# A change to a kernel

A Trainium2 kernel in raw Bass. Each change is traced through the code before it is run; then its result is given, and at the end why.

## The inputs

The reference program's inputs, by name, type and shape:

~~~text
x: float32 [8, 128, 512]
ctx_4096: float32 [8, 128, 512]
mask_BxSxS2_ff0: float32 [8, 128, 128]
L0_attn_w1: float32 [512, 512]
L0_attn_w2: float32 [512, 512]
L0_attn_b2: float32 [512]
L0_attn_sparse_mask: float32 [512, 512]
L0_xattn_wq: float32 [512, 4096]
L0_xattn_wk: float32 [512, 1024]
L0_xattn_wv: float32 [512, 1024]
L0_xattn_wo: float32 [4096, 512]
L0_ffn_w1q: float32 [1376, 128]
L0_ffn_a1: float32 [2, 512]
L0_ffn_b1: float32 [1376, 2]
L0_ffn_w3q: float32 [1376, 128]
L0_ffn_a3: float32 [2, 512]
L0_ffn_b3: float32 [1376, 2]
L0_ffn_w2q: float32 [512, 344]
L0_ffn_a2: float32 [2, 1376]
L0_ffn_b2: float32 [512, 2]
~~~

## The kernel

This version passes the check below. Parts that the changes do not touch are left out, as marked.

~~~python
from contextlib import ExitStack
import numpy as np
import concourse.bass as bass
from concourse import mybir
F32 = mybir.dt.float32
F32R = mybir.dt.float32r
ALU = mybir.AluOpType
ACT = mybir.ActivationFunctionType
AX = mybir.AxisListType
P = 128
B, S, D = 8, 128, 512
KC = D // P
TOK = B * S
HALF = TOK // 2
QH, KV, DK = 32, 8, 128
HG = QH // KV
FF = 1376
FQ = FF // 4
FT = (FQ + P - 1) // P
EPS = 1e-5
RANK = 2
LORA_SCALE = 0.5
STK = 96
LOWEST = -3.4e38
SLOTS = KV * B
TE = HG + 1
CH_A, CH_CTX = 8, 8
CH0 = CH_A + CH_CTX
CH_PAIR, CH_EVEN = 20, 11
NCH = CH0 + KV // 2 * CH_PAIR
WK, WQ = 0, 1
WV = WQ + HG
RING = 4
LAG = 3
FIRST, BODY = 2, 16
TURNS = 3
SPLIT_AT = [[[0], [1], [2], [3], [4, 5], [6, 7], [8], [9, 10]],
            [[0], [1], [2], [3], [4], [5], [6], [7, 8]]]
def first_chunk(g):
    return CH0 + CH_PAIR * (g // 2) + CH_EVEN * (g % 2)
def place_of(c):
    p, i = (c - CH0) // CH_PAIR, (c - CH0) % CH_PAIR
    g, i = (2 * p, i) if i < CH_EVEN else (2 * p + 1, i - CH_EVEN)
    if i < WV:
        return g, ("k", 0) if i == WK else ("q", i - WQ)
    if g % 2 == 0 and i < WV + 2:
        return g, ("v", i - WV)
    return g, ("o", i - WV - 2 * (g % 2 == 0))
def tiles_of(n):
    if n == -1:
        return list(range(TE)) + [TE, TE + 1]
    half = {3: (n + 5) // 4, 0: (n + 4) // 4, 1: (n + 3) // 4, 2: (n + 2) // 4}[n % 4]
    if half >= 2 * KV:
        return []
    return [TE * half + e for e in {3: [0, 1], 0: [2], 1: [3], 2: [4]}[n % 4]]
def chunks_of(n):
    if n >= SLOTS - B:
        return []
    g = n // B + 1
    return [first_chunk(g) + i for i in SPLIT_AT[g % 2][n % B]]
def decoder_block(nc, stream, x, mask, consts, spmask, b2, w1q, w3q, w2q, a_cols, bg_rows, bu_rows,
                  a2_cols, b2_rows, out):
    with ExitStack() as ctx:
        def sem(name):
            return ctx.enter_context(nc.semaphore(name))
        def sb(scope, name, shape, dt=F32):
            return scope.enter_context(nc.sbuf_tensor(name, shape, dt))
        ps = ctx.enter_context(nc.psum_tensor("ps", [P, 8, 512], F32))
# ... lines 69 to 158 left out
        g2_raw = sb(r3, "g2_raw", [P, FT, D])
        bd_raw = sb(r3, "bd_raw", [STK, D])
        gs_h = sb(r3, "gs_h", [P, FT, HALF], F32R)
        v_s = sb(r3, "v_s", [STK, HALF], F32R)
        g2_h = sb(r3, "g2_h", [P, FT, D], F32R)
        bd_s = sb(r3, "bd_s", [STK, D], F32R)
# ... lines 165 to 167 left out
        gsum = sb(r3, "gsum", [P, FT, HALF])
        lacc0 = sb(r3, "lacc0", [P, RANK + 1, HALF])
        sil = sb(r3, "sil", [P, 2, HALF])
        gate = sb(r3, "gate", [P, 2, HALF])
        prod = sb(r3, "prod", [P, HALF])
        g2_l = sb(r3, "g2_l", [P, FT, D], F32R)
# ... lines 174 to 177 left out
        lacc = [lacc0, lacc1]
# ... lines 179 to 199 left out
        womm, accd = sem("womm"), sem("accd")
        in_ff = [sem(f"in_ff{i}") for i in range(4)]
        a_hi, a_lo, g_hi, g_lo = sem("a_hi"), sem("a_lo"), sem("g_hi"), sem("g_lo")
        bs_hi, bg_lod, bu_lod = sem("bs_hi"), sem("bg_lod"), sem("bu_lod")
        g2_hi, g2_lo = sem("g2_hi"), sem("g2_lo")
        bd_hi, bd_lo, seld = sem("bd_hi"), sem("bd_lo"), sem("seld")
        t3, t3_hi, t3_lo, xsum = sem("t3"), sem("t3_hi"), sem("t3_lo"), sem("xsum")
        xs_hid, xs_lod = sem("xs_hid"), sem("xs_lod")
        umm, u_hid, u_lod = sem("umm"), sem("u_hid"), sem("u_lod")
        gu, sild, gated, gsd, gs_hid, gs_lod = (sem("gu"), sem("sild"), sem("gated"), sem("gsd"),
                                                sem("gs_hid"), sem("gs_lod"))
        l_dve, prodd, l_pool, l_sum = sem("l_dve"), sem("prodd"), sem("l_pool"), sem("l_sum")
        l_hid, l_lod, vm, v3_hi, v3_lo = (sem("l_hid"), sem("l_lod"), sem("vm"), sem("v3_hi"),
                                          sem("v3_lo"))
        down, outd, stored = sem("down"), sem("outd"), [sem(f"stored{i}") for i in range(4)]
        def three(pe, dst, a_hi, a_lo, b_hi, b_lo, first, last):
            pe.matmul(dst, a_hi, b_hi, start=first, stop=False)
            pe.matmul(dst, a_hi, b_lo, start=False, stop=False)
            return pe.matmul(dst, a_lo, b_hi, start=False, stop=last)
        def f(ap):
            return ap.bitcast(F32)
        def at(value, per_turn, turn):
            return value if turn is None else turn * per_turn + value
        def chunk_dst(c):
            if c < CH_A:
                return (w2_h, w2_l)[0][:, c // 2] if c % 2 else w1_h[:, c // 2], \
                    w2_l[:, c // 2] if c % 2 else w1_l[:, c // 2]
            if c < CH0:
                k, hf = (c - CH_A) // 2, (c - CH_A) % 2
# ... lines 229 to 233 left out
            if kind == "o":
                return wo_h[:, g % 2, i, :], wo_l[:, g % 2, i, :]
            pair = (wk_h[:], wk_l[:]) if kind == "k" else (wq_h[:, i], wq_l[:, i])
            return tuple(p.rearrange("p k c -> p (k c)") for p in pair)
        def chunk_src(c):
            src = stg[:, c % RING, :]
            if c >= CH0 and place_of(c)[1][0] == "v":
                return src.rearrange("p (k c) -> p k c", k=KC)
            return src
        def values_of(n):
            b = n % B
            return (vo_h[:, b, :], vo_l[:, b, :]) if n // B % 2 else (ve_h[:, b % 2, :], ve_l[:, b % 2, :])
        def makes_values(n):
            return n < SLOTS and n // B % 2 == 0
        def value_count(n):
            return B * (n // (2 * B)) + (n % B + 1 if n // B % 2 == 0 else B)
        turns_a = [(1, 0), (1, 1)]
        for b in range(B + LAG):
            turns_a += [(1, b + 2)] * (b + 2 < B) + [(2, b - LAG)] * (b >= LAG)
        place_a = {t: i for i, t in enumerate(turns_a)}
        early_tiles = {B - 1: [0], B: [1, 2], B + 1: [3, 4], B + 2: [5, 6]}
        PRE = 4
        def early_chunks(b):
            rest = CH0 + CH_EVEN - CH_A - PRE
            return range(CH_A + PRE + rest * b // (B + LAG), CH_A + PRE + rest * (b + 1) // (B + LAG))
        UPS = FT * 4
        TAIL = SLOTS - B + 2
        LATE = TAIL + 1
        t3_bank = [7, 2, 7, 2, 7, 7, 7, 7]
        down_bank = [4, 5, 7, 4, 5, 7, 4, 0]
        def up_of(i):
            t = i % UPS // 4
            return i // UPS, t, i % 4, min(P, FQ - t * P)
        loop_slots = range(FIRST, FIRST + BODY)
        tail_slots = range(FIRST + BODY * TURNS, SLOTS + 2)
        TPT, CPT, VPT = TE * BODY // 4, CH_PAIR, B
        block = ctx.enter_context(nc.Block())
        @block.sync
        def _(sp):
            def load_chunk(c, turn=None, src=None):
                if c >= RING:
                    if c - RING < CH_A:
                        sp.wait_ge(wlo, c - RING + 1)
                    else:
                        sp.wait_ge(chunk_lo, at(c - RING - CH_A + 1, RING, turn))
                sp.dma_start(stg[:, c % RING, :], stream[c] if src is None else src)\
                  .then_inc(in_stg[c % RING], 16)
            for c in range(RING):
                load_chunk(c)
            sp.dma_start(cst[:], consts).then_inc(in_cst, 16)
            for b in range(2):
                sp.dma_start(xres[:, b, :], x[b]).then_inc(in_x[b], 16)
# ... lines 286 to 300 left out
            sp.wait_ge(tile_mm, TE * 2 * KV)
            sp.wait_ge(vmm, SLOTS // 2)
            sp.wait_ge(chunk_lo, NCH - CH_A)
            sp.dma_start(a_raw[:], a_cols.rearrange("(k p) c -> p k c", p=P)).then_inc(in_ff[0], 16)
            sp.dma_start(g1_raw[:], w1q).then_inc(in_ff[0], 16)
            sp.dma_start(g3_raw[:], w3q).then_inc(in_ff[0], 16)
            sp.dma_start(bg_raw[:], bg_rows).then_inc(in_ff[1], 16)
            sp.dma_start(bu_raw[:], bu_rows).then_inc(in_ff[1], 16)
            sp.dma_start(a2c[:], a2_cols).then_inc(in_ff[3], 16)
            sp.wait_ge(womm, SLOTS - B)
            sp.dma_start(g2_raw[:, 0:FT - 1, :], w2q[0:(FT - 1) * P].rearrange("(t p) n -> p t n", p=P))\
              .then_inc(in_ff[2], 16)
            sp.dma_start(g2_raw[0:FQ - (FT - 1) * P, FT - 1, :], w2q[(FT - 1) * P:FQ]).then_inc(in_ff[2], 16)
            sp.dma_start(bd_raw[:], b2_rows).then_inc(in_ff[2], 16)
            for b in range(B):
                sp.wait_ge(outd, b + 1)
# ... lines 317 to 320 left out
        def _(pe):
# ... lines 322 to 330 left out
            def transpose_a(norm, b):
                i = place_a[norm, b]
                pe.wait_ge(xnd, i + 1)
                if i >= 2:
                    pe.wait_ge(tr_lo, i - 1)
                for k in range(KC):
                    mm = pe.transpose(ps[:, 4 + i % 2, k * P:(k + 1) * P],
                                      xn[:, i % 2, k * P:(k + 1) * P], ident)
                mm.then_inc(tr, 1)
# ... lines 340 to 382 left out
            def transpose_c(b):
                pe.wait_ge(xnd, len(turns_a) + b + 1)
                last = b if b > 4 else b - 1
                if last > 0:
                    pe.wait_ge(xsum, last)
                for k in range(KC):
                    mm = pe.transpose(ps[:, t3_bank[b], k * P:(k + 1) * P],
                                      xn3[:, b % 2, k * P:(k + 1) * P], ident)
                mm.then_inc(t3, 1)
            def slot(n, turn=None):
                b, g = n % B, n // B
                if n < SLOTS:
# ... lines 395 to 413 left out
                if n >= 2:
# ... lines 415 to 419 left out
                    for h in range(HG):
                        cols = slice(h * P, (h + 1) * P)
                        mm = three(pe, ps[:, 6, :], o_h[:, cols], o_l[:, cols],
                                   wo_h[:, (m // B) % 2, h, :], wo_l[:, (m // B) % 2, h, :],
                                   h == 0, h == HG - 1)
                    mm.then_inc(womm, 1)
                if makes_values(n):
                    pe.wait_ge(chunk_lo, at(first_chunk(g) + WV + 2 - CH_A, CPT, turn))
# ... lines 428 to 442 left out
            def lora_in(hf):
                pe.wait_ge(a_lo, 1)
                pe.wait_ge(t3_lo, 4 * hf + 4)
                for k in range(KC):
                    mm = three(pe, ps[0:STK, 3 + hf, :], a_h[:, k, :], a_l[:, k, :],
                               xc_h[:, k, :], xc_l[:, k, :], k == 0, k == KC - 1)
                mm.then_inc(umm, 1)
            def up(i):
                hf, t, j, rows = up_of(i)
                cols = slice(j * FQ + t * P, j * FQ + t * P + rows)
                toks = slice(hf * HALF, (hf + 1) * HALF)
                if i == 0:
                    pe.wait_ge(g_lo, 4)
                if i % UPS == 0:
                    pe.wait_ge(xs_lod, hf + 1)
                if i >= 2:
                    pe.wait_ge(gated, i - 1)
                halves = ((0, g1_h, g1_l, bg_s, bg_lod), (1, g3_h, g3_l, bu_s, bu_lod))
                for s, w_h, w_l, _, _ in halves:
                    three(pe, ps[0:rows, 2 * s + i % 2, :], w_h[:, cols], w_l[:, cols], xs_h[:, toks],
                          xs_l[:, toks], True, False)
                if i % UPS == 0:
                    pe.wait_ge(u_lod, hf + 1)
                for s, _, _, rows_s, parts in halves:
                    if i == 0:
                        pe.wait_ge(parts, 1)
                    mm = pe.matmul(ps[0:rows, 2 * s + i % 2, :], rows_s[:, cols], u_s[:, toks],
                                   start=False, stop=True)
                mm.then_inc(gu, 1)
            def lora_out(hf):
                pe.wait_ge(seld, 1)
                pe.wait_ge(l_lod, hf + 1)
                if hf == 1:
                    pe.wait_ge(v3_lo, 1)
                for r in range(RANK):
                    pe.matmul(ps[0:STK, 6, :], sel[:, r, :], lo_h[:, r, :], start=(r == 0), stop=False)
                    mm = pe.matmul(ps[0:STK, 6, :], sel[:, r, :], lo_l[:, r, :], start=False,
                                   stop=(r == RANK - 1))
                mm.then_inc(vm, 1)
            def down_rows(b, t):
                if t == 0:
                    if b == 0:
                        pe.wait_ge(g2_lo, 1)
                    if 3 <= b < B - 1:
                        pe.wait_ge(outd, b - 2)
                    if b == B - 1:
                        pe.wait_ge(gated, 2 * UPS - 1)
                pe.wait_ge(gs_lod, FT * (b // 4) + t + 1)
                rows = min(P, FQ - t * P)
                cols = slice((b % 4) * S, (b % 4 + 1) * S)
                three(pe, ps[:, down_bank[b], :], gs_h[0:rows, t, cols], gs_l[0:rows, t, cols],
                      g2_h[0:rows, t, :], g2_l[0:rows, t, :], t == 0, False)
            def down_lora(b):
                pe.wait_ge(bd_lo, 1)
                pe.wait_ge(v3_lo, b // 4 + 1)
                cols = slice((b % 4) * S, (b % 4 + 1) * S)
                pe.matmul(ps[:, down_bank[b], :], v_s[:, cols], bd_s[:], start=False, stop=True)\
                  .then_inc(down, 1)
            for n in range(FIRST):
# ... lines 502 to 504 left out
                    slot(n, turn)
            for n in tail_slots:
                slot(n)
                if n == SLOTS:
                    lora_in(0)
            up(0)
            up(1)
            transpose_c(B - 3)
            for i in range(2, UPS):
                up(i)
                if i == 3:
                    transpose_c(B - 2)
                if i == 5:
                    transpose_c(B - 1)
                if i == 7:
                    lora_in(1)
            for i in range(UPS, 2 * UPS):
                up(i)
                if i == UPS + 2:
                    lora_out(0)
                if i == UPS + 3:
                    for b in range(4):
                        for t in range(FT):
                            down_rows(b, t)
                        down_lora(b)
            for t in range(FT):
                for b in range(4, B):
                    down_rows(b, t)
            lora_out(1)
            for b in range(4, B):
                down_lora(b)
        @block.scalar
        def _(act):
            def chunk(c, turn=None):
                act.wait_ge(in_stg[c % RING], at(16 * (c // RING + 1), 16 * CPT // RING, turn))
                if c >= CH0:
                    g, (kind, i) = place_of(c)
                    if kind in "kq" and g >= 1:
                        e = 0 if kind == "k" else 1 + i
                        act.wait_ge(tile_mm, at(TE * (2 * g - 1) + e + 1, TPT, turn))
                    elif kind == "v" and g >= 2:
                        act.wait_ge(vmm, at(B * (g // 2), VPT, turn))
                    elif kind == "o" and g >= 2:
                        act.wait_ge(womm, at(B * (g - 1), BODY, turn))
                    elif kind == "o":
                        act.wait_ge(wprod, KC)
                act.copy(chunk_dst(c)[0], chunk_src(c)).then_inc(chunk_hi, 1)
            for c in range(CH_A):
                chunk(c)
            act.wait_ge(in_cst, 16)
            act.copy(ones[:], ones_raw).then_inc(ones_d, 1)
            act.wait_ge(in_b2, 16)
            act.wait_ge(ones_d, 1)
            act.copy(b2_s[:], b2_raw[:]).then_inc(b2_hi, 1)
            for m in range(KC):
                act.wait_ge(attd, m + 1)
                act.copy(at_h[:, m, :], atf[:, m, :]).then_inc(at_hid, 1)
            def split_a(norm, b):
                i = place_a[norm, b]
                act.wait_ge(tr, i + 1)
                act.copy(xT_h[:, :, b * S:(b + 1) * S],
                         ps[:, 4 + i % 2, :].rearrange("p (k t) -> p k t", k=KC)).then_inc(tr_hi, 1)
            split_a(1, 0)
# ... lines 568 to 582 left out
            def split_q(n, turn):
                act.wait_ge(rope_add, at(TE * (n // 4) + TE, TPT, turn))
                if n >= 1:
                    act.wait_ge(scored, at(n, BODY, turn))
                act.copy(qs_h[:], qr[:, (n // 4) % 2, :, (n % 4) * P:(n % 4 + 1) * P]).then_inc(q_hi, 1)
            def split_c(b):
                act.wait_ge(t3, b + 1)
                if b >= 4:
                    act.wait_ge(umm, 1)
                act.copy(xc_h[:, :, (b % 4) * S:(b % 4 + 1) * S],
                         ps[:, t3_bank[b], :].rearrange("p (k t) -> p k t", k=KC)).then_inc(t3_hi, 1)
            def split_p(m, turn):
                act.wait_ge(pT, at(m + 1, BODY, turn))
                if m >= 1:
                    act.wait_ge(pv, at(m, BODY, turn))
                act.copy(pT_h[:], ps[:, 4, :]).then_inc(pT_hid, 1)
            def slot(n, turn=None):
                if n >= 2:
                    m = n - 2
                    act.wait_ge(pv, at(m + 1, BODY, turn))
                    if m >= 1:
                        act.wait_ge(womm, at(m, BODY, turn))
                    act.copy(o_h[:], ps[:, 5, :]).then_inc(o_hid, 1)
                if TAIL + 3 <= n <= SLOTS:
                    split_c(n - TAIL - 3)
                if n + 1 < SLOTS:
                    split_q(n + 1, turn)
                if LATE <= n <= SLOTS:
                    split_p(n - 1, turn)
                if n < SLOTS:
                    act.wait_ge(maxed, at(n + 1, BODY, turn))
                    for h in range(HG):
# ... lines 615 to 622 left out
                if makes_values(n):
                    act.wait_ge(vmm, at(value_count(n), VPT, turn))
                    if n >= 2:
                        act.wait_ge(pv, at(n - 1, BODY, turn))
                    act.copy(values_of(n)[0], ps[:, 7, 0:P])
                    act.copy(values_of(n + B)[0], ps[:, 7, P:2 * P]).then_inc(v_hid, 1)
            def weights_hi(n):
                if n == TAIL + 2:
                    act.wait_ge(in_ff[0], 3 * 16)
                    act.copy(a_h[:], a_raw[:]).then_inc(a_hi, 1)
                    act.copy(g1_h[:], g1_raw[:]).then_inc(g_hi, 1)
                if n == TAIL + 3:
                    act.copy(g3_h[:], g3_raw[:]).then_inc(g_hi, 1)
                if n == TAIL + 4:
                    act.wait_ge(in_ff[1], 2 * 16)
                    act.copy(bg_s[:], bg_raw[:]).then_inc(bs_hi, 1)
                if n == TAIL + 5:
                    act.copy(bu_s[:], bu_raw[:]).then_inc(bs_hi, 1)
            def split_sum(hf):
                cols = slice(hf * HALF, (hf + 1) * HALF)
                act.wait_ge(xsum, 4 * hf + 4)
                act.copy(xs_h[:, cols], xs_f[:]).then_inc(xs_hid, 1)
                act.wait_ge(umm, hf + 1)
                act.mul(u_s[:, cols], ps[0:STK, 3 + hf, :], LORA_SCALE).then_inc(u_hid, 1)
            def silu(i):
                hf, t, j, rows = up_of(i)
                act.wait_ge(gu, i + 1)
                if i >= 2:
                    act.wait_ge(gated, i - 1)
                act.activation(sil[0:rows, i % 2, :], ps[0:rows, i % 2, :], ACT.Silu).then_inc(sild, 1)
            def weigh(i):
                hf, t, j, rows = up_of(i)
                act.wait_ge(gated, i + 1)
                if i % UPS == 1:
                    dst = lacc[hf][0:rows, RANK, :]
                else:
                    if i >= 5:
                        act.wait_ge(l_pool, i // 2 - 1 - hf)
                    dst = prod[0:rows, :]
                act.activation(dst, gate[0:rows, i % 2, :], ACT.Copy, scale=a2c[0:rows, t * 4 + j, 1:2])\
                   .then_inc(prodd, 1)
            def split_gs(hf, t):
                rows = min(P, FQ - t * P)
                act.wait_ge(gsd, (hf * FT + t + 1) * 3)
                if hf == 1:
                    act.wait_ge(down, 4)
                elif t == 0:
                    act.wait_ge(womm, SLOTS)
                act.copy(gs_h[0:rows, t, :], gsum[0:rows, t, :]).then_inc(gs_hid, 1)
            def split_lora(hf):
                act.wait_ge(l_sum, hf + 1)
                if hf == 1:
                    act.wait_ge(vm, 1)
                act.copy(lo_h[:], lacc[hf][:, 0:RANK, :]).then_inc(l_hid, 1)
            def split_v(hf):
                act.wait_ge(vm, hf + 1)
                if hf == 1:
                    act.wait_ge(down, 4)
                act.mul(v_s[:], ps[0:STK, 6, :], LORA_SCALE).then_inc(v3_hi, 1)
            split_q(0, None)
            for n in range(FIRST):
                slot(n)
            with act.Fori(0, TURNS) as turn:
                for n in loop_slots:
                    slot(n, turn)
            for n in tail_slots:
                slot(n)
                weights_hi(n)
            split_sum(0)
            split_c(4)
            act.wait_ge(in_ff[3], 16)
            for i in range(2 * UPS):
                silu(i)
                if i % 2 and i < 2 * UPS - 1:
                    weigh(i)
                if i == 1:
                    split_c(5)
                if i == 3:
                    split_c(6)
                if i == 5:
                    split_c(7)
                    act.wait_ge(womm, SLOTS)
                    act.wait_ge(in_ff[2], 3 * 16)
                    act.copy(g2_h[:, 0:FT - 1, :], g2_raw[:, 0:FT - 1, :])
                    act.copy(g2_h[0:FQ - (FT - 1) * P, FT - 1, :], g2_raw[0:FQ - (FT - 1) * P, FT - 1, :])\
                       .then_inc(g2_hi, 1)
                if i == 7:
                    split_sum(1)
                    act.copy(bd_s[:], bd_raw[:]).then_inc(bd_hi, 1)
                    act.copy(sel[:], sel_raw.rearrange("p (r c) -> p r c", r=RANK)).then_inc(seld, 1)
                if i % 4 == 0 and i:
                    split_gs((i // 4 - 1) // FT, (i // 4 - 1) % FT)
                if i == UPS + 1:
                    split_lora(0)
                if i == UPS + 3:
                    split_v(0)
            split_gs(1, FT - 1)
            split_lora(1)
            split_v(1)
        @block.vector
        def _(dve):
            def norm_stats(norm, b):
                i = norm * B + b
                if i >= 2:
                    dve.wait_ge(agg, i - 1)
                dve.bn_stats(stats[:, i % 2, :], xres[:, b, :]).then_inc(bns, 1)
                dve.wait_ge(bns, i + 1)
                dve.bn_aggr(mv[:, norm, b, :], stats[:, i % 2, :]).then_inc(agg, 1)
                dve.wait_ge(agg, i + 1)
                dve.tensor_scalar(vep[:, norm, b:b + 1], mv[:, norm, b, 1:2], EPS, None, ALU.add)\
                   .then_inc(vepd, 1)
            def apply_norm(dst, norm, b):
                return dve.tensor_scalar(dst, xres[:, b, :], mv[:, norm, b, 0:1],
                                         rstd[:, norm, b:b + 1], ALU.subtract, ALU.mult)
            def norm_a(norm, b):
                i = place_a[norm, b]
                dve.wait_ge(powd, b // 2 + 1 if norm == 1 else B // 2 + b + 1)
                if i >= 2:
                    dve.wait_ge(tr, i - 1)
                apply_norm(xn[:, i % 2, :], norm - 1, b).then_inc(xnd, 1)
            def split_a(norm, b):
                i = place_a[norm, b]
                cols = slice(b * S, (b + 1) * S)
                dve.wait_ge(tr_hi, i + 1)
                dve.tensor_tensor(xT_l[:, :, cols], ps[:, 4 + i % 2, :].rearrange("p (k t) -> p k t", k=KC),
                                  f(xT_h[:, :, cols]), ALU.subtract).then_inc(tr_lo, 1)
            for c in range(CH_A):
                dve.wait_ge(chunk_hi, c + 1)
                hi, lo = chunk_dst(c)
                dve.tensor_tensor(lo, stg[:, c % RING, :], f(hi), ALU.subtract).then_inc(wlo, 1)
                if c in (3, 4):
                    dve.wait_ge(in_x[c - 3], 16)
# ... lines 755 to 760 left out
            dve.wait_ge(b2_hi, 1)
            dve.tensor_tensor(b2_s[32:64, :], b2_raw[32:64, :], f(b2_s[32:64, :]), ALU.subtract)\
               .then_inc(b2_lo, 1)
            dve.wait_ge(in_spm, 16)
            for m in range(KC):
                dve.wait_ge(wprod, m + 1)
                dve.tensor_tensor(atf[:, m, :], ps[:, m, :], spm[:, m, :], ALU.mult).then_inc(attd, 1)
            for m in range(KC):
                dve.wait_ge(at_hid, m + 1)
                dve.tensor_tensor(at_l[:, m, :], atf[:, m, :], f(at_h[:, m, :]), ALU.subtract)\
                   .then_inc(at_lod, 1)
                if m == 1:
# ... lines 773 to 775 left out
            def rope(t, turn):
# ... lines 777 to 785 left out
                def table(lo, hi, tab):
                    return tab[lo:hi, :].rearrange("p (a s) -> p a s", a=1).to_broadcast([hi - lo, 4, S])
                dve.tensor_tensor(qr[:, half % 2, e, :].rearrange("p (b s) -> p b s", b=4), src,
                                  table(0, DK, cosT), ALU.mult)
                dve.tensor_tensor(dst[0:h], src[h:DK], table(h, DK, sinT), ALU.mult)
                dve.tensor_tensor(dst[h:DK], src[0:h], table(0, h, sinT), ALU.mult).then_inc(rope_mul, 1)
            for b in range(B + LAG):
                if b >= LAG:
# ... lines 794 to 813 left out
            def split_sum(hf):
                cols = slice(hf * HALF, (hf + 1) * HALF)
                dve.wait_ge(xs_hid, hf + 1)
                dve.tensor_tensor(xs_l[:, cols], xs_f[:], f(xs_h[:, cols]), ALU.subtract)\
                   .then_inc(xs_lod, 1)
                dve.wait_ge(u_hid, hf + 1)
                dve.scalar_tensor_tensor(out=u_s[32:64, cols], in0=ps[32:64, 3 + hf, :], scalar=LORA_SCALE,
                                         in1=f(u_s[32:64, cols]), op0=ALU.mult, op1=ALU.subtract)\
                   .then_inc(u_lod, 1)
            def split_p(m, turn):
                dve.wait_ge(pT_hid, at(m + 1, BODY, turn))
                dve.tensor_tensor(pT_l[:], ps[:, 4, :], f(pT_h[:]), ALU.subtract).then_inc(pT_lod, 1)
            def split_c(b):
                cols = slice((b % 4) * S, (b % 4 + 1) * S)
                dve.wait_ge(t3_hi, b + 1)
                dve.tensor_tensor(xc_l[:, :, cols], ps[:, t3_bank[b], :].rearrange("p (k t) -> p k t", k=KC),
                                  f(xc_h[:, :, cols]), ALU.subtract).then_inc(t3_lo, 1)
                if b == 4:
                    dve.wait_ge(xs_lod, 1)
                dve.tensor_reduce(xs_f[:, cols], ps[:, t3_bank[b], :].rearrange("p (k t) -> p t k", k=KC),
                                  AX.X, ALU.add).then_inc(xsum, 1)
            def slot(n, turn=None):
                b = n % B
                if n >= 2:
                    dve.wait_ge(o_hid, at(n - 1, BODY, turn))
                if n < SLOTS:
                    if n >= 2:
                        dve.wait_ge(pT, at(n - 1, BODY, turn))
                    dve.wait_ge(scored, at(n + 1, BODY, turn))
                if n >= 2:
                    dve.tensor_tensor(o_l[:], ps[:, 5, :], f(o_h[:]), ALU.subtract).then_inc(o_lod, 1)
                if n < SLOTS:
                    for h in range(HG):
                        last = dve.tensor_tensor_reduce(pr[:, n % 2, h, :], ps[:, n % 2, h * P:(h + 1) * P],
# ... lines 848 to 850 left out
                    dve.wait_ge(masked, at(n + 1, BODY, turn))
                    dve.tensor_scalar(nmx[:, n % 2, :], mx[:, n % 2, :], -1.0, None, ALU.mult)\
                       .then_inc(maxed, 1)
                if n == SLOTS + 1:
                    split_sum(0)
                if LATE <= n <= SLOTS:
                    split_p(n - 1, turn)
                if n >= TAIL + 3:
                    split_c(n - TAIL - 3)
                if n < SLOTS:
                    dve.wait_ge(expd, at(n + 1, BODY, turn))
                    if n >= 2:
# ... lines 863 to 868 left out
                if n >= 2:
                    m = n - 2
                    dve.wait_ge(womm, at(m + 1, BODY, turn))
                    if m >= B:
                        dve.wait_ge(accd, at(m - B + 1, BODY, turn))
# ... lines 874 to 877 left out
                        norm_stats(2, n - TAIL)
                if makes_values(n):
                    dve.wait_ge(v_hid, at(value_count(n), VPT, turn))
                    for i in range(2):
                        hi, lo = values_of(n + B * i)
                        last = dve.tensor_tensor(lo, ps[:, 7, i * P:(i + 1) * P], f(hi), ALU.subtract)
                    last.then_inc(v_lod, 1)
            def norm_c(b):
                dve.wait_ge(powd, B // 2 + B + 1 + b)
                if b >= 2:
                    dve.wait_ge(t3, b - 1)
                elif b == 0:
                    dve.wait_ge(tile_mm, TE * 2 * KV)
                apply_norm(xn3[:, b % 2, :], 2, b).then_inc(xnd, 1)
            def stack_lo(stk, raw, src, count, done):
                dve.wait_ge(src, count)
                dve.tensor_tensor(stk[64:STK, :], raw[64:STK, :], f(stk[64:STK, :]), ALU.subtract)\
                   .then_inc(done, 1)
            def gate_up(i):
                hf, t, j, rows = up_of(i)
                dst = gsum[0:rows, t, :] if j == 0 else gate[0:rows, i % 2, :]
                dve.wait_ge(sild, i + 1)
                if j == 0 and hf == 1:
                    dve.wait_ge(gs_lod, t + 1)
                if j and i >= 3:
                    dve.wait_ge(gsd, 3 * (i // 4) + max(j - 2, 0))
                    if j % 2:
                        dve.wait_ge(prodd, i // 2)
                dve.tensor_tensor(dst, ps[0:rows, 2 + i % 2, :], sil[0:rows, i % 2, :], ALU.mult)\
                   .then_inc(gated, 1)
                dve.wait_ge(gated, i + 1)
                for r in range(RANK):
                    if r == 1 and i % 2 and i < 2 * UPS - 1:
                        continue
                    c = a2c[0:rows, t * 4 + j, r:r + 1]
                    if i % UPS == 0:
                        dve.tensor_scalar(lacc[hf][:, r, :], dst, c, None, ALU.mult).then_inc(l_dve, 1)
                    else:
                        dve.wait_ge(l_dve, 3 * (i // 2) + (0 if r == 0 else -1) + (i % 2) * (1 + r))
                        dve.scalar_tensor_tensor(out=lacc[hf][0:rows, r, :], in0=dst, scalar=c,
                                                 in1=lacc[hf][0:rows, r, :], op0=ALU.mult, op1=ALU.add)\
                           .then_inc(l_dve, 1)
            def split_gs(hf, t):
                rows = min(P, FQ - t * P)
                dve.wait_ge(gs_hid, hf * FT + t + 1)
                dve.tensor_tensor(gs_l[0:rows, t, :], gsum[0:rows, t, :], f(gs_h[0:rows, t, :]),
                                  ALU.subtract).then_inc(gs_lod, 1)
            def sum_lora(hf):
                dve.wait_ge(l_dve, (hf + 1) * UPS * 3 // 2 + hf)
                dve.wait_ge(l_pool, (hf + 1) * (UPS // 2 - 1) - hf)
                dve.tensor_tensor(lacc[hf][:, 1, :], lacc[hf][:, 1, :], lacc[hf][:, RANK, :], ALU.add)\
                   .then_inc(l_sum, 1)
            def split_lora(hf):
                dve.wait_ge(l_hid, hf + 1)
                dve.tensor_tensor(lo_l[:], lacc[hf][:, 0:RANK, :], f(lo_h[:]), ALU.subtract)\
                   .then_inc(l_lod, 1)
            def split_v(hf):
                dve.wait_ge(v3_hi, hf + 1)
                dve.scalar_tensor_tensor(out=v_s[32:64, :], in0=ps[32:64, 6, :], scalar=LORA_SCALE,
                                         in1=f(v_s[32:64, :]), op0=ALU.mult, op1=ALU.subtract)\
                   .then_inc(v3_lo, 1)
            def add_out(b):
                dve.wait_ge(down, b + 1)
                if b >= 4:
                    dve.wait_ge(stored[b % 4], 16)
                dve.tensor_tensor(ost[:, b % 4, :], ps[:, down_bank[b], :], xres[:, b, :], ALU.add)\
                   .then_inc(outd, 1)
            dve.wait_ge(in_mask, 16)
            for n in range(FIRST):
                slot(n)
            with dve.Fori(0, TURNS) as turn:
                for n in loop_slots:
                    slot(n, turn)
            for n in tail_slots:
                slot(n)
                if n >= TAIL + 1:
                    norm_c(n - TAIL - 1)
                if n == TAIL + 3:
                    dve.wait_ge(a_hi, 1)
                    dve.tensor_tensor(a_l[:], a_raw[:], f(a_h[:]), ALU.subtract).then_inc(a_lo, 1)
                if n == SLOTS + 1:
                    stack_lo(bu_s, bu_raw, bs_hi, 2, bu_lod)
            dve.wait_ge(in_ff[3], 16)
            for i in range(2 * UPS):
                if i % 4 == 1 and i > 1:
                    split_gs((i // 4 - 1) // FT, (i // 4 - 1) % FT)
                gate_up(i)
                if i == 0:
                    norm_c(B - 1)
                if i == 1:
                    split_c(5)
                if i == 3:
                    split_c(6)
                if i == 5:
                    split_c(7)
                if i == 7:
                    split_sum(1)
                    stack_lo(bd_s, bd_raw, bd_hi, 1, bd_lo)
                if i == UPS:
                    sum_lora(0)
                if i == UPS + 1:
                    split_lora(0)
                if i == UPS + 3:
                    split_v(0)
                    for b in range(4):
                        add_out(b)
            sum_lora(1)
            split_gs(1, FT - 1)
            split_lora(1)
            split_v(1)
            for b in range(4, B):
                add_out(b)
        @block.gpsimd
        def _(pool):
            def chunk(c, turn=None):
                pool.wait_ge(chunk_hi, at(c + 1, CPT, turn))
                hi, lo = chunk_dst(c)
                pool.tensor_tensor(lo, chunk_src(c), f(hi), ALU.subtract).then_inc(chunk_lo, 1)
            pool.wait_ge(in_cst, 16)
            def inverse_a(i):
                pool.wait_ge(vepd, 2 * i + 2)
                pool.tensor_tensor(rstd[:, 0, 2 * i:2 * i + 2], vep[:, 0, 2 * i:2 * i + 2],
                                   minus_half[:, 0:2], ALU.pow).then_inc(powd, 1)
            def add_rope(t, turn):
                half, e = t // TE, t % TE
                pool.wait_ge(rope_mul, at(t + 1, TPT, turn))
                pool.tensor_tensor(qr[:, half % 2, e, :], qr[:, half % 2, e, :], rot[:, t % 2, :], ALU.add)\
                    .then_inc(rope_add, 1)
            def split_q(n, turn):
                pool.wait_ge(q_hi, at(n + 1, BODY, turn))
                pool.tensor_tensor(qs_l[:], qr[:, (n // 4) % 2, :, (n % 4) * P:(n % 4 + 1) * P],
                                   f(qs_h[:]), ALU.subtract).then_inc(q_lo, 1)
            inverse_a(0)
            inverse_a(1)
            for c in range(CH_A, CH_A + PRE):
                chunk(c)
            for b in range(B + LAG):
# ... lines 1015 to 1026 left out
                for t in early_tiles.get(b, []):
                    add_rope(t, None)
                    if t == TE - 1:
                        split_q(0, None)
            def slot(n, turn=None):
                if n + 1 < SLOTS:
                    split_q(n + 1, turn)
                if n < SLOTS:
                    pool.wait_ge(recd, at(n + 1, BODY, turn))
                    pool.tensor_tensor(pr[:, n % 2], pr[:, n % 2],
                                       rc[:, n % 2, :].rearrange("p (h a) -> p h a", a=1)
                                       .to_broadcast([P, HG, P]), ALU.mult).then_inc(normd, 1)
                for c in chunks_of(n):
                    chunk(c, turn)
                for t in tiles_of(n):
                    add_rope(t, turn)
# ... lines 1043 to 1047 left out
            def inverse_c(b):
                pool.wait_ge(vepd, 2 * B + b + 1)
                pool.tensor_tensor(rstd[:, 2, b:b + 1], vep[:, 2, b:b + 1], minus_half[:, 0:1], ALU.pow)\
                    .then_inc(powd, 1)
            for n in tail_slots:
                slot(n)
                if TAIL + 3 <= n <= SLOTS:
                    i, piece = divmod(n - TAIL - 3, 2)
                    hi, lo, raw = ((g1_h, g1_l, g1_raw), (g3_h, g3_l, g3_raw))[i]
                    cols = slice(piece * FF // 2, (piece + 1) * FF // 2)
                    pool.wait_ge(g_hi, i + 1)
                    pool.tensor_tensor(lo[:, cols], raw[:, cols], f(hi[:, cols]), ALU.subtract)\
                        .then_inc(g_lo, 1)
                if n >= TAIL:
                    inverse_c(n - TAIL)
                if n == SLOTS:
                    pool.wait_ge(powd, B // 2 + 2 * B - 1)
                    pool.wait_ge(bs_hi, 1)
                    pool.tensor_tensor(bg_s[64:STK, :], bg_raw[64:STK, :], f(bg_s[64:STK, :]), ALU.subtract)\
                        .then_inc(bg_lod, 1)
                    pool.wait_ge(bg_lod, 1)
            for i in range(2 * UPS):
                hf, t, j, rows = up_of(i)
                if j:
                    pool.wait_ge(gated, i + 1)
                    if i > 1:
                        pool.wait_ge(gsd, 3 * (i // 4) + j - 1)
                    pool.tensor_tensor(gsum[0:rows, t, :], gsum[0:rows, t, :], gate[0:rows, i % 2, :],
                                       ALU.add).then_inc(gsd, 1)
                if i % 2 and i % UPS != 1 and i < 2 * UPS - 1:
                    pool.wait_ge(prodd, (i + 1) // 2)
                    if i > 3:
                        pool.wait_ge(l_pool, i // 2 - 1 - hf)
                    pool.tensor_tensor(lacc[hf][0:rows, RANK, :], lacc[hf][0:rows, RANK, :], prod[0:rows, :],
                                       ALU.add).then_inc(l_pool, 1)
                if i == 4:
                    r = FQ - (FT - 1) * P
                    pool.wait_ge(g2_hi, 1)
                    pool.tensor_tensor(g2_l[:, 0:FT - 1, :], g2_raw[:, 0:FT - 1, :],
                                       f(g2_h[:, 0:FT - 1, :]), ALU.subtract)
                    pool.tensor_tensor(g2_l[0:r, FT - 1, :], g2_raw[0:r, FT - 1, :],
                                       f(g2_h[0:r, FT - 1, :]), ALU.subtract).then_inc(g2_lo, 1)
def _rope_tables():
    inv = 1.0 / 10000.0 ** (np.arange(0, DK, 2, dtype=np.float32) / np.float32(DK))
    ang = np.arange(S, dtype=np.float32)[None, :] * inv.astype(np.float32)[:, None]
    share = np.float64(DK) ** -0.25
    c, s = np.cos(ang.astype(np.float32)) * share, np.sin(ang.astype(np.float32)) * share
    return np.concatenate([c, c]).astype(np.float32), np.concatenate([s, -s]).astype(np.float32)
def _stack(rows, at_row):
    st = np.zeros((STK, rows.shape[1]), rows.dtype)
    for g in range(3):
        st[32 * g + at_row:32 * g + at_row + RANK] = rows
    return st
def kernel(x, ctx_4096, mask_BxSxS2_ff0, L0_attn_w1, L0_attn_w2, L0_attn_b2, L0_attn_sparse_mask,
           L0_xattn_wq, L0_xattn_wk, L0_xattn_wv, L0_xattn_wo, L0_ffn_w1q, L0_ffn_a1, L0_ffn_b1,
           L0_ffn_w3q, L0_ffn_a3, L0_ffn_b3, L0_ffn_w2q, L0_ffn_a2, L0_ffn_b2):
    import concourse.bacc as _bacc
    from concourse.bass_utils import run_bass_kernel_spmd as _run
    a = np.asarray
    f32 = a(x).dtype
# ... lines 1108 to 1113 left out
        for hf in range(2):
            stream[CH_A + 2 * k + hf] = ctxT[k * P:(k + 1) * P, hf * HALF:(hf + 1) * HALF]
    def heads(w):
        w = a(w)
        return w.reshape(KC, P, -1, P).transpose(2, 1, 0, 3).reshape(-1, P, KC * P)
# ... lines 1119 to 1135 left out
    for g in range(3):
        a_cols[:, 32 * g + RANK:32 * g + 2 * RANK] = a3[:, 32 * g + RANK:32 * g + 2 * RANK]
    a2 = a(L0_ffn_a2).reshape(RANK, 4, FQ)
    a2_cols = np.zeros((P, FT, 4, RANK), f32)
    for t in range(FT):
        rows = min(P, FQ - t * P)
        a2_cols[:rows, t] = a2[:, :, t * P:t * P + rows].transpose(2, 1, 0)
    arrays = {
# ... lines 1144 to 1151 left out
    for name, v in arrays.items():
        v = np.ascontiguousarray(v)
        given[f"in_{name}"] = v
        args.append(nc.dram_tensor(f"in_{name}", v.shape, mybir.dt.from_np(v.dtype), kind="ExternalInput").ap())
    args.append(nc.dram_tensor("out", (B, S, D), F32, kind="ExternalOutput").ap())
# ... lines 1157 to 1160 left out
~~~

## The check

Each version is built for the chip and then run in the instruction-level simulator with its race detector on. The run must end, and the outputs must be finite and agree with the reference within bounds. A version can fail by a data race, a semaphore race, a deadlock, NaN or inf, wrong values, a read of memory that it has not written, or a refusal by the build. The simulator fills memory that was never written with NaN and refuses most reads of bytes that still belong to an earlier tile. The race detector takes semaphore waits and drains, with what follows from them, as order. Queue order serves between TensorE's matmuls and transposes, except in the row-tile case below; on another engine it does not order a compute instruction's write after an earlier compute instruction's read, whatever the distance. It also counts as data races, when nothing orders them, two engines on one PSUM bank and 32-partition quadrant, reads included; two matmuls from different row tiles of one tiling mode into one bank and quadrant; and two Pool instructions in which different Q7 cores both read or both write the same 16 partitions, the cores being counted from each operand's start partition. A wait on an engine's compute instruction covers its earlier compute instructions. Most reads of SBUF or PSUM bytes last written under another tensor's name are refused, padding included.

## Change 1, to the kernel above

~~~diff
--- before.py
+++ after.py
@@ -264,6 +264,8 @@
         def up_of(i):
             t = i % UPS // 4
             return i // UPS, t, i % 4, min(P, FQ - t * P)
+        def weighed(i):
+            return 3 * (i // 2) + 2 + i % 2
         loop_slots = range(FIRST, FIRST + BODY)
         tail_slots = range(FIRST + BODY * TURNS, SLOTS + 2)
         TPT, CPT, VPT = TE * BODY // 4, CH_PAIR, B
@@ -520,9 +522,9 @@
                     lora_in(1)
             for i in range(UPS, 2 * UPS):
                 up(i)
-                if i == UPS + 2:
+                if i == UPS + 3:
                     lora_out(0)
-                if i == UPS + 3:
+                if i == UPS + 4:
                     for b in range(4):
                         for t in range(FT):
                             down_rows(b, t)
@@ -638,6 +640,13 @@
                     act.copy(bg_s[:], bg_raw[:]).then_inc(bs_hi, 1)
                 if n == TAIL + 5:
                     act.copy(bu_s[:], bu_raw[:]).then_inc(bs_hi, 1)
+                if n == SLOTS:
+                    act.wait_ge(womm, SLOTS - B)
+                    act.wait_ge(in_ff[2], 3 * 16)
+                    act.copy(bd_s[:], bd_raw[:]).then_inc(bd_hi, 1)
+                    act.copy(g2_h[:, 0:FT - 1, :], g2_raw[:, 0:FT - 1, :])
+                    act.copy(g2_h[0:FQ - (FT - 1) * P, FT - 1, :], g2_raw[0:FQ - (FT - 1) * P, FT - 1, :])\
+                       .then_inc(g2_hi, 1)
             def split_sum(hf):
                 cols = slice(hf * HALF, (hf + 1) * HALF)
                 act.wait_ge(xsum, 4 * hf + 4)
@@ -701,21 +710,15 @@
                     split_c(6)
                 if i == 5:
                     split_c(7)
-                    act.wait_ge(womm, SLOTS)
-                    act.wait_ge(in_ff[2], 3 * 16)
-                    act.copy(g2_h[:, 0:FT - 1, :], g2_raw[:, 0:FT - 1, :])
-                    act.copy(g2_h[0:FQ - (FT - 1) * P, FT - 1, :], g2_raw[0:FQ - (FT - 1) * P, FT - 1, :])\
-                       .then_inc(g2_hi, 1)
                 if i == 7:
                     split_sum(1)
-                    act.copy(bd_s[:], bd_raw[:]).then_inc(bd_hi, 1)
                     act.copy(sel[:], sel_raw.rearrange("p (r c) -> p r c", r=RANK)).then_inc(seld, 1)
+                if i == UPS + 1:
+                    split_lora(0)
+                if i == UPS + 4:
+                    split_v(0)
                 if i % 4 == 0 and i:
                     split_gs((i // 4 - 1) // FT, (i // 4 - 1) % FT)
-                if i == UPS + 1:
-                    split_lora(0)
-                if i == UPS + 3:
-                    split_v(0)
             split_gs(1, FT - 1)
             split_lora(1)
             split_v(1)
@@ -893,28 +896,36 @@
                 dve.wait_ge(src, count)
                 dve.tensor_tensor(stk[64:STK, :], raw[64:STK, :], f(stk[64:STK, :]), ALU.subtract)\
                    .then_inc(done, 1)
+            def gated_tile(i):
+                hf, t, j, rows = up_of(i)
+                return gsum[0:rows, t, :] if j == 0 else gate[0:rows, i % 2, :]
             def gate_up(i):
                 hf, t, j, rows = up_of(i)
-                dst = gsum[0:rows, t, :] if j == 0 else gate[0:rows, i % 2, :]
                 dve.wait_ge(sild, i + 1)
                 if j == 0 and hf == 1:
                     dve.wait_ge(gs_lod, t + 1)
+                if i >= 3:
+                    dve.wait_ge(l_dve, weighed(i - 2))
                 if j and i >= 3:
                     dve.wait_ge(gsd, 3 * (i // 4) + max(j - 2, 0))
                     if j % 2:
                         dve.wait_ge(prodd, i // 2)
-                dve.tensor_tensor(dst, ps[0:rows, 2 + i % 2, :], sil[0:rows, i % 2, :], ALU.mult)\
+                dve.tensor_tensor(gated_tile(i), ps[0:rows, 2 + i % 2, :], sil[0:rows, i % 2, :], ALU.mult)\
                    .then_inc(gated, 1)
+            def weigh(i):
+                hf, t, j, rows = up_of(i)
                 dve.wait_ge(gated, i + 1)
                 for r in range(RANK):
                     if r == 1 and i % 2 and i < 2 * UPS - 1:
                         continue
                     c = a2c[0:rows, t * 4 + j, r:r + 1]
                     if i % UPS == 0:
-                        dve.tensor_scalar(lacc[hf][:, r, :], dst, c, None, ALU.mult).then_inc(l_dve, 1)
+                        dve.tensor_scalar(lacc[hf][:, r, :], gated_tile(i), c, None, ALU.mult)\
+                           .then_inc(l_dve, 1)
                     else:
-                        dve.wait_ge(l_dve, 3 * (i // 2) + (0 if r == 0 else -1) + (i % 2) * (1 + r))
-                        dve.scalar_tensor_tensor(out=lacc[hf][0:rows, r, :], in0=dst, scalar=c,
+                        dve.wait_ge(l_dve, weighed(i - 2 if r and i % 2 == 0 else i - 1)
+                                    - (r == 0 and i % 2))
+                        dve.scalar_tensor_tensor(out=lacc[hf][0:rows, r, :], in0=gated_tile(i), scalar=c,
                                                  in1=lacc[hf][0:rows, r, :], op0=ALU.mult, op1=ALU.add)\
                            .then_inc(l_dve, 1)
             def split_gs(hf, t):
@@ -957,11 +968,14 @@
                     dve.tensor_tensor(a_l[:], a_raw[:], f(a_h[:]), ALU.subtract).then_inc(a_lo, 1)
                 if n == SLOTS + 1:
                     stack_lo(bu_s, bu_raw, bs_hi, 2, bu_lod)
+                    stack_lo(bd_s, bd_raw, bd_hi, 1, bd_lo)
             dve.wait_ge(in_ff[3], 16)
             for i in range(2 * UPS):
+                gate_up(i)
+                if i:
+                    weigh(i - 1)
                 if i % 4 == 1 and i > 1:
                     split_gs((i // 4 - 1) // FT, (i // 4 - 1) % FT)
-                gate_up(i)
                 if i == 0:
                     norm_c(B - 1)
                 if i == 1:
@@ -972,15 +986,15 @@
                     split_c(7)
                 if i == 7:
                     split_sum(1)
-                    stack_lo(bd_s, bd_raw, bd_hi, 1, bd_lo)
                 if i == UPS:
                     sum_lora(0)
                 if i == UPS + 1:
                     split_lora(0)
-                if i == UPS + 3:
+                if i == UPS + 4:
                     split_v(0)
                     for b in range(4):
                         add_out(b)
+            weigh(2 * UPS - 1)
             sum_lora(1)
             split_gs(1, FT - 1)
             split_lora(1)
@@ -1066,8 +1080,17 @@
                     pool.tensor_tensor(bg_s[64:STK, :], bg_raw[64:STK, :], f(bg_s[64:STK, :]), ALU.subtract)\
                         .then_inc(bg_lod, 1)
                     pool.wait_ge(bg_lod, 1)
+            pool.wait_ge(womm, SLOTS)
+            pool.wait_ge(g2_hi, 1)
+            pool.tensor_tensor(g2_l[:, 0:FT - 1, :], g2_raw[:, 0:FT - 1, :],
+                               f(g2_h[:, 0:FT - 1, :]), ALU.subtract)
+            r = FQ - (FT - 1) * P
+            pool.tensor_tensor(g2_l[0:r, FT - 1, :], g2_raw[0:r, FT - 1, :],
+                               f(g2_h[0:r, FT - 1, :]), ALU.subtract).then_inc(g2_lo, 1)
             for i in range(2 * UPS):
                 hf, t, j, rows = up_of(i)
+                if j == 1:
+                    pool.wait_ge(l_dve, weighed(i - 1))
                 if j:
                     pool.wait_ge(gated, i + 1)
                     if i > 1:
@@ -1080,13 +1103,6 @@
                         pool.wait_ge(l_pool, i // 2 - 1 - hf)
                     pool.tensor_tensor(lacc[hf][0:rows, RANK, :], lacc[hf][0:rows, RANK, :], prod[0:rows, :],
                                        ALU.add).then_inc(l_pool, 1)
-                if i == 4:
-                    r = FQ - (FT - 1) * P
-                    pool.wait_ge(g2_hi, 1)
-                    pool.tensor_tensor(g2_l[:, 0:FT - 1, :], g2_raw[:, 0:FT - 1, :],
-                                       f(g2_h[:, 0:FT - 1, :]), ALU.subtract)
-                    pool.tensor_tensor(g2_l[0:r, FT - 1, :], g2_raw[0:r, FT - 1, :],
-                                       f(g2_h[0:r, FT - 1, :]), ALU.subtract).then_inc(g2_lo, 1)
 def _rope_tables():
     inv = 1.0 / 10000.0 ** (np.arange(0, DK, 2, dtype=np.float32) / np.float32(DK))
     ang = np.arange(S, dtype=np.float32)[None, :] * inv.astype(np.float32)[:, None]
~~~

### Trace

1. The hunks in order.
 - `weighed(i)` is a new count helper.
 - PE: `lora_out(0)` moves to `UPS + 3`, and the first four down rows to `UPS + 4`.
 - ACT `weights_hi` at `n == SLOTS`: writes `bd_s` and `g2_h` after `womm` at `SLOTS - B` and `in_ff[2]` at 48. The later copies and one `womm` wait at `SLOTS` go.
 - ACT loop: `split_lora(0)` and `split_v(0)` (now at `UPS + 4`) come before `split_gs`.
 - DVE: `gate_up` loses its weighing, which becomes `weigh(i - 1)` after `gate_up(i)`. There are new `l_dve` waits, `split_gs` follows, `stack_lo(bd_s...)` moves to n = 65, and `split_v(0)` with `add_out` moves to `UPS + 4`.
 - Pool: `g2_l` is made before the loop after `womm` at 64, and a `l_dve` wait is added at `j == 1`.

2. Constants: FQ = 344, FT = 3, UPS = 12, so i runs 0 to 23. SLOTS = 64, TAIL = 58, and the tail slots end at 65.

3. Does `weighed` count correctly? An even i increments `l_dve` twice; an odd i once, except i = 23, twice. After weigh(0), (1), (2), (3) the count is 2, 3, 5, 6, and the formula gives 2, 3, 5, 6. After weigh(11) both give 18, which is what `sum_lora(0)` waits for. After weigh(22) it is 35 and after weigh(23) 37. `sum_lora(1)` waits for 2*12*3//2 + 1 = 37. All increments come from DVE in order, so each wait has one meaning.

4. Are the accumulations in `weigh` ordered?
 - i = 1, r = 0 waits 2 - 1 = 1, the first write of plane 0.
 - i = 2, r = 0 waits 3, after weigh(1); r = 1 waits weighed(0) = 2, the last write of plane 1.
 - i = 13, r = 0 waits 20 - 1 = 19, weigh(12)'s plane 0.
 - i = 14, r = 1 waits 20.
 - i = 23, r = 0 waits 34 and r = 1 waits 35.
 Each is the producing increment.

5. Can a deferred read find its tile overwritten? `gate_up(i)` writes `gate[i % 2]`, while weigh(i - 1) reads the other plane or `gsum`. The write over weigh(i - 2)'s tile has `dve.wait_ge(l_dve, weighed(i - 2))` from i = 3; at i = 2 plane 0 of `gate` has no earlier use. At i = 3 the wait is 3, reached in iteration 2.
 Pool's reads: i = 3 waits `gsd` 1; i = 5 waits 3; i = 7 waits 4, the add of i = 5. ACT's read: i = 7 waits `prodd` 3, covering weighs 1, 3, 5. These hold for plane 1. Plane 0 at i = 6 was last read by Pool at i = 2, under `gsd` 3.

6. Pool adds in place into `gsum[t]`, which weigh(i - 1) reads when i has j = 1. Is that write held? `if j == 1: pool.wait_ge(l_dve, weighed(i - 1))` gives 2 at i = 1, 8 at i = 5, 20 at i = 13. DVE issues weigh(i - 1) right after gate_up(i), which needs no Pool add of i, so there is no cycle. The rewrite of `gsum[0]` at i = 12 waits `gs_lod` 1 and `l_dve` weighed(10), covering the split and every reader.

7. Does `split_gs` after `gate_up` lock anything? At i = 5 gate_up needs `sild` 6. ACT gets there past its split_gs(0,0) at i = 4, which needs `gsd` 3 from Pool's i = 3. At i = 12, 16 and 20 the `gs_lod` targets 1, 2, 3 are produced at i = 5, 9, 13. That closes.

8. The crossing around i = 12 to 16. DVE at 12 runs weigh(11), then sum_lora(0), with `l_pool` 5 from Pool's i = 3, 5, 7, 9, 11. ACT at 13 does weigh(13), then split_lora(0). DVE at 13 does split_gs(0,2), fed by ACT's i = 12, then split_lora(0). PE issues up(15), then lora_out(0), which waits `l_lod` 1. PE then issues up(16), needing `gated` 15, and starts the down rows with `gs_lod` at most 3, available.
 ACT at 16 now does split_v(0) before split_gs(1,0), which waits `down` 4. Would the old order have mattered? `down` needs `v3_lo` 1, which needs `v3_hi` from split_v(0), so the new order feeds it. DVE at 16 does split_v(0) and add_out(0) after gate_up(16). Batch 3 on PE waits `outd` 1, supplied by add_out(0). No cycle remains.

9. PSUM banks. Down batches 0 to 3 use 4, 5, 7, 4. Bank 4's LoRA result was read by ACT and DVE in split_sum(1) at i = 7, and bank 7 by split_c(7) at i = 5; up(16)'s wait for `gated` 15 covers both DVE reads, and `u_lod` covers ACT's. Later, batch 4 on bank 5 waits `outd` 2, batch 5 on bank 7 waits 3, batch 6 on bank 4 waits 4. Batch 7 on bank 0 waits `gated` 23. Bank 6 is rewritten only after `v3_lo` 1.

10. The early `g2_h` and `bd_s`: whose bytes do they take? The allocations before `r3` are left out. The printed sizes per partition are `g2_raw` + `bd_raw` = 6 + 2 KiB, `gs_h` + `v_s` = 8 KiB, `g2_h` + `bd_s` = 8 KiB. One parity of `wo_h` or `wo_l` is 4*512*4 = 8 KiB. The raw pair loads after `womm` 56 and `gs_h` waits 64, which agrees with blocks over `wo_h` even, `wo_h` odd, then `wo_l` even. That is an inference. If so, group 6 is the last even group and its last matmul is m = 55, count 56: the new wait is exact. The Pool writer of those bytes finished before SP's `chunk_lo` wait, which `in_ff[2]` carries.

11. Is the ACT wait at n = 64 reachable? Count 56 comes from PE slot 57, and SP's loads need only that, `tile_mm` 80 from PE slot 58, and earlier counts. DVE waits `bd_hi` at n = 65, after ACT's slot 64. `bd_hi` follows the whole copy, and `in_ff[2]` 48 is all three DMAs. The DMA page of the Trainium skill says only a full count means landed; 48 is the full total.

12. Removed ACT `womm` 64 wait at i = 5: `split_gs(0, 0)` at i = 4 keeps the same wait, so `sel` and later writes stay behind it. `g2_l` now has Pool's own `womm` 64. That also implies `o_hid` and `o_lod` for the last slot. Whether its bytes held anything read later by DVE is in the left-out lines.

13. Pool neighbours: `bg_s` starts at partition 64, and `pool.wait_ge(bg_lod, 1)` stands before the g2 pair. The pair and the `gsum` adds start at partition 0, so each Q7 core keeps its partitions. Operands are SBUF only, legal for Pool. Only rows 0 to 87 of plane 2 are copied, subtracted and read by PE. `g2_hi` rides on ACT's second copy and covers the first.

14. Weighing: counts, overwrites and the crossing at 16 all close. The riskiest new access is the ACT write of `g2_h` at n = 64, closed by `act.wait_ge(womm, SLOTS - B)` if the inferred layout holds; the early `g2_l` carries a smaller doubt. The forecast is a pass, with the hidden layout as the remaining risk.

Verdict before the run: it passes the check (chance of passing: 80 in 100).

### Result

The version passed the check.

## Why change 1 passed

A near version failed with a data race:

~~~text
RaceCondition: Single-core race (core 0)
WRITE(gate) without proper synchronization with prior op READ(gate) which is DVE instruction #1288, but this WRITE is only synchronized with DVE instructions through #1284.
Prior Instruction I-5390 : DVE TensorScalarPtr wait:S[l_dve]>=1 out=[dt.float32@lacc0_set:[[1536, 128], [1, 512]]] in=[dt.float32@gate_set+512:[[1024, 128], [1, 512]], dt.float32@a2c_set+2:[[24, 128], [1, 1]], dt.float32@lacc0_set:[[1536, 128], [1, 512]]] op0=AluOpType.mult reverse0=False op1=AluOpType.add reverse1=False apply_transpose=False is_tensor_scalar_addr=False is_scalar_tensor_tensor=True is_tensor_tensor_scan=False negate_second_output=False  update:S[l_dve]++1
[cut]
~~~

From that version to this one:

~~~diff
--- before.py
+++ after.py
@@ -265,4 +265,6 @@
             t = i % UPS // 4
             return i // UPS, t, i % 4, min(P, FQ - t * P)
+        def weighed(i):
+            return 3 * (i // 2) + 2 + i % 2
         loop_slots = range(FIRST, FIRST + BODY)
         tail_slots = range(FIRST + BODY * TURNS, SLOTS + 2)
@@ -903,4 +905,6 @@
                 if j == 0 and hf == 1:
                     dve.wait_ge(gs_lod, t + 1)
+                if i >= 3:
+                    dve.wait_ge(l_dve, weighed(i - 2))
                 if j and i >= 3:
                     dve.wait_ge(gsd, 3 * (i // 4) + max(j - 2, 0))
@@ -920,5 +924,6 @@
                            .then_inc(l_dve, 1)
                     else:
-                        dve.wait_ge(l_dve, 3 * (i // 2) + (0 if r == 0 else -1) + (i % 2) * (1 + r))
+                        dve.wait_ge(l_dve, weighed(i - 2 if r and i % 2 == 0 else i - 1)
+                                    - (r == 0 and i % 2))
                         dve.scalar_tensor_tensor(out=lacc[hf][0:rows, r, :], in0=gated_tile(i), scalar=c,
                                                  in1=lacc[hf][0:rows, r, :], op0=ALU.mult, op1=ALU.add)\
@@ -1086,5 +1091,5 @@
                 hf, t, j, rows = up_of(i)
                 if j == 1:
-                    pool.wait_ge(l_dve, 3 * (i // 2) + 2)
+                    pool.wait_ge(l_dve, weighed(i - 1))
                 if j:
                     pool.wait_ge(gated, i + 1)
~~~

Deferring `weigh(i - 1)` until after `gate_up(i)` could most easily break the reuse of `gate`. `weigh(1)` reads plane 1 in iteration 2, and `gate_up(3)` writes that plane next. The near version's message names this pair: the prior instruction waits `l_dve>=1`, reads `gate_set+512` and updates `lacc0`, so it is `weigh(1)` with r = 0, #1288.

In the near version, `gate_up(3)` reached `weigh` only through `gsd` 1. Pool's add at i = 1 had waited for `l_dve` 2, the second write of `weigh(0)`, which is likely #1284. This version adds `dve.wait_ge(l_dve, weighed(i - 2))`. At i = 3 that is 3, the increment of #1288 itself.

The kernel before the change needed no such line. `gate_up(2)` ran after the weighing of 1, and its `dve.wait_ge(gated, i + 1)` covered that read before `gate_up(3)`. The deciding rule is the check's: outside TensorE, queue order does not order a compute instruction's write after an earlier compute instruction's read, while a wait on an engine's compute instruction covers its earlier compute instructions.

The third hunk matters only at i = 23, r = 1: the wait rises from 34 to 35, the plane-1 write of `weigh(22)`. Formerly `gated` 24 covered that write. The printed message does not show that pair, so its failure is not run.

The trace in hindsight. The forecast was right. Step 5 decided it: it names `dve.wait_ge(l_dve, weighed(i - 2))` and gets 3 at i = 3, the pair in the near version's message. Step 4 also has the right 35 at i = 23, r = 1, though it does not say that the old formula gave 34. Step 10 rested on an inferred layout and step 12 left a doubt about the bytes under `g2_l`; the pass settles both for the simulator's check only, without showing the layout. Nothing here was run on a chip.

To carry over. When a read is deferred past the next write on the same Vector queue, recount which semaphore value still covers that read before its tile is rewritten, and recheck accumulation waits that relied on the old instruction order.
